# A change to a kernel

A Trainium2 kernel in Tile for eight cores. Each change is traced through the code before it is run; then its result is given, and at the end why.

## The inputs

From the reference program:

~~~python
kernel_name = 'mk_macaron_d1_jaxref_r8_6e2d94'
~~~

The reference program's inputs, by name, type and shape, before any split over the cores:

~~~text
L0_attn_x: bfloat16 [1, 2048, 128]
L0_attn_norm1_w: bfloat16 [128]
L0_attn_norm1_b: bfloat16 [128]
L0_attn_norm2_w: bfloat16 [128]
L0_attn_norm2_b: bfloat16 [128]
L0_attn_wq: bfloat16 [128, 128]
L0_attn_wk: bfloat16 [128, 128]
L0_attn_wv: bfloat16 [128, 128]
L0_attn_wo: bfloat16 [128, 128]
L0_attn_w1: bfloat16 [512, 128]
L0_attn_b1: bfloat16 [512]
L0_attn_w2: bfloat16 [128, 512]
L0_attn_b2: bfloat16 [128]
L0_attn_ls1: bfloat16 [128]
L0_attn_ls2: bfloat16 [128]
L0_ffn_Wr: bfloat16 [128, 8]
L0_ffn_Wu: bfloat16 [7, 128, 512]
L0_ffn_Wg: bfloat16 [7, 128, 512]
L0_ffn_Wd: bfloat16 [7, 512, 128]
L0_ffn_Wu_s: bfloat16 [128, 512]
L0_ffn_Wg_s: bfloat16 [128, 512]
L0_ffn_Wd_s: bfloat16 [512, 128]
~~~

## The kernel

This version passes the check below. Lines that stand in the diff are not repeated here, as marked.

~~~python
import numpy as np
import concourse.bass as bass
import concourse.tile as tile
from concourse import mybir
from concourse.kernels.custom_comms.mesh import tile_mesh_allgather_device
F = mybir.dt.float32
B = mybir.dt.bfloat16
H = mybir.dt.float16
I32 = mybir.dt.int32
ACT = mybir.ActivationFunctionType
OP = mybir.AluOpType
AX = mybir.AxisListType
EPS = 1e-5
WINDOW = 125
CAP = 64
NS = 7 * CAP
RT8 = float(np.sqrt(8.0))
def input_shard_spec():
    return {"L0_attn_x": (None, ("core_a", "core_b", "hbm"), None)}
def _consts():
    import ml_dtypes
    i = np.arange(128)
    ident = np.eye(128)
    ustrict = (i[:, None] < i[None, :]).astype(np.float64)
    rm = np.zeros((128, 128))
    for e in range(128):
        j = e % 8
        if j < 4:
            rm[e + 4, e] = -1.0
        else:
            rm[e - 4, e] = 1.0
    own = ((i[None, :] - i[:, None] >= 0) & (i[None, :] - i[:, None] < WINDOW)).astype(np.float64)
    prev = ((i[None, :] + 128 - i[:, None]) < WINDOW).astype(np.float64)
    hd = i // 8
    before = (hd // 4) * 4 + (hd % 4 + 3) % 4
    bdrot = (hd[:, None] == before[None, :]).astype(np.float64)
    c1 = np.concatenate([ident, ustrict], 1).astype(ml_dtypes.bfloat16)
# ... lines 38 to 44 stand in the diff
        t = np.arange(256) + c * 256
        f = t[None, :] * inv[i % 4][:, None]
        tab[c, :, 0:256] = np.cos(f)
        tab[c, :, 256:512] = np.sin(f)
        tab[c, :, 512:640] = prev * (1.0 if c > 0 else 0.0)
        tab[c, :, 640:642] = 1.0 if c > 0 else 0.0
    return c1, c2, cf, tab.astype(np.float16)
class K:
    pass
# ... lines 54 to 65 stand in the diff
    def __call__(self, out, lhsT, rhs, stop=False):
        self.nc.tensor.matmul(out, lhsT=lhsT, rhs=rhs, start=self.start, stop=stop, skip_group_check=True)
        self.start = False
def moe(k, src, last, hooks, warm):
    nc, tc, wp, pp, dp = k.nc, k.tc, k.wp, k.pp, k.dp
    sfx = "_m2" if last else "_m1"
# ... lines 72 to 113 stand in the diff
    warm(5 if last else 2)
    sl = dp.tile([128, 2, 8], F, name="sl" + sfx)
# ... lines 116 to 184 stand in the diff
    tok = (lambda b: slice(b, None, 2)) if last else (lambda b: slice(b * 128, (b + 1) * 128))
    y = dp.tile([128, 4, 128], B, name="y" + sfx)
    ps = dp.tile([128, 4], F, name="psl" + sfx)
    pq = pp.tile([128, 4], F, name="pq", tag="b")
    yp = pp.tile([128, 4, 128], F, name="yp", tag="b")
    acc = pp.tile([128, 2, 128], F, name="acc", tag="b")
    add = Acc(nc)
# ... lines 192 to 210 stand in the diff
                o = (i * 4 + c) * CAP
                nc.tensor.matmul(yp[i * CAP:(i + 1) * CAP, g, :], lhsT=hts[g][:, o:o + CAP], rhs=k.Wd[:, 2 * g + i, c, :], start=(c == 0), stop=(c == 3))
    def eY(g):
        w = NE[g] * CAP
        nc.scalar.activation(y[0:w, g, :], yp[0:w, g, :], ACT.Copy, scale=ps[0:w, g:g + 1])
    def eC(g):
        w = NE[g] * CAP
        for b in range(2):
# ... lines 219 to 225 stand in the diff
            ww = min(128, NS - 128 * gg)
            nc.tensor.matmul(pq[0:ww, gg:gg + 1], lhsT=P[:, b, gg * 128:gg * 128 + ww], rhs=ph[:, b:b + 1], start=(b == 0), stop=(b == 1))
# ... lines 228 to 234 stand in the diff
            add(acc[:, b, :], hs[:, c, tok(b)], k.Wd_s[:, c, :])
    if last:
        for b in range(2):
            for q in range(2):
                add(acc[64 * q:64 * q + 64, b, :], k.ident_f[:, b::2], src[:, q, :])
    else:
# ... lines 241 to 254 stand in the diff
    eC(1)
    eD(2)
    eS(3)
    eY(2)
    eC(2)
    hook("late")
    eD(3)
    eY(3)
    eC(3)
    return acc
def attention(k, x1, hooks):
    nc, tc, wp, pp, dp = k.nc, k.tc, k.wp, k.pp, k.dp
    warm = Warm(k)
    st = dp.tile([128, 2, 6], F, name="sta")
    mv = dp.tile([128, 2, 2], F, name="mva")
    for b in range(2):
        nc.vector.bn_stats(st[:, b, :], x1[:, b, :])
    for b in range(2):
        nc.vector.bn_aggr(mv[:, b, :], st[:, b, :])
    r1 = dp.tile([128, 2], F, name="r1")
    r12 = dp.tile([128, 2], F, name="r12")
    rsqrt(k, r12[:], mv[:, :, 1], EPS * EPS / (1.0 + EPS))
    rsqrt(k, r1[:], mv[:, :, 1], EPS)
    x1s = dp.tile([128, 2, 128], F, name="x1s")
    nc.vector.tensor_copy(x1s[:], x1[:])
    hooks["weights"]()
    warm(2)
    hooks["ffn"]()
    warm(3)
    zh = dp.tile([128, 2, 128], B, name="zh")
    zhp = pp.tile([128, 256], B, name="zhp", tag="b")
    hT = dp.tile([128, 256], B, name="hT")
    for b in range(2):
        nc.vector.tensor_scalar(zh[:, b, :], x1[:, b, :], mv[:, b, 0:1], r12[:, b:b + 1], OP.subtract, OP.mult)
        nc.tensor.transpose(zhp[:, b * 128:(b + 1) * 128], zh[:, b, :], k.ident)
        warm(2)
    nc.vector.tensor_scalar(hT[:], zhp[:], k.vec[:, 0:1], k.vec[:, 1:2], OP.mult, OP.add)
    zr = dp.tile([128, 2, 128], F, name="zr")
    raw = pp.tile([128, 2, 256], F, name="raw", tag="b")
    rot = pp.tile([128, 2, 256], F, name="rot", tag="b")
    for t, i in ((rot, 1), (raw, 0)):
        nc.tensor.matmul(t[:, 0, :], lhsT=k.wkT[:, i * 128:i * 128 + 128], rhs=hT[:], start=True, stop=True)
        nc.tensor.matmul(t[:, 1, :], lhsT=k.wqT[:, i * 128:i * 128 + 128], rhs=hT[:], start=True, stop=True)
    vp = pp.tile([128, 2, 128], F, name="vp", tag="b")
    for b in range(2):
        nc.tensor.matmul(vp[:, b, :], lhsT=hT[:, b * 128:(b + 1) * 128], rhs=k.wvT[:], start=True, stop=True)
    hx = k.hx
    sq = dp.tile([128, 2, 256], B, name="sq")
    trot = dp.tile([128, 2, 256], B, name="trot")
    traw = dp.tile([128, 2, 256], B, name="traw")
    kqr = dp.tile([128, 2, 256], B, name="kqr")
    kr, qr = kqr[:, 0, :], kqr[:, 1, :]
    kmx = dp.tile([128, 2], F, name="kmx")
    kq = dp.tile([128, 2], F, name="kq")
    cos = k.tab[:, 0:256].unsqueeze(1).broadcast_to([128, 2, 256])
# ... lines 310 to 393 stand in the diff
    st2 = dp.tile([128, 2, 6], F, name="st2")
    mv2 = dp.tile([128, 2, 2], F, name="mv2")
    rb = dp.tile([128, 2], F, name="rb")
    zb = dp.tile([128, 2, 128], B, name="zb")
    fps, fos = {}, {}
    xbT = dp.tile([128, 2, 128], F, name="xbT")
    def t1(qb):
        op = ops[qb]
        nc.vector.reciprocal(rd[:, qb, :], op[:, :, 8])
        nc.vector.tensor_tensor(o[:, qb, :].rearrange("p (h d) -> p h d", d=8), op[:, :, 0:8], rd[:, qb, :].unsqueeze(2).broadcast_to([128, 16, 8]), OP.mult)
        oTp = pp.tile([128, 128], B, name="oTp", tag="b")
        nc.tensor.transpose(oTp[:], o[:, qb, :], k.ident)
        return oTp
    def t2(qb, oTp):
        nc.vector.tensor_copy(oT[:, qb, :], oTp[:])
        ao = pp.tile([128, 128], F, name="ao", tag="b")
        nc.tensor.matmul(ao[:], lhsT=oT[:, qb, :], rhs=k.woT[:], start=True, stop=True)
        return ao
    def t3(qb, ao):
        nc.vector.tensor_tensor(b1[:, qb, :], ao[:], zr[:, qb, :], OP.add)
        nc.vector.bn_stats(st2[:, qb, :], b1[:, qb, :])
        nc.vector.bn_aggr(mv2[:, qb, :], st2[:, qb, :])
        rsqrt(k, rb[:, qb:qb + 1], mv2[:, qb, 1:2], EPS)
        nc.gpsimd.tensor_tensor(xb[:, qb, :], x1s[:, qb, :], b1[:, qb, :], OP.add)
    def t4(qb):
        nc.vector.tensor_scalar(zb[:, qb, :], b1[:, qb, :], mv2[:, qb, 0:1], rb[:, qb:qb + 1], OP.subtract, OP.mult)
        zbp = pp.tile([128, 128], B, name="zbp", tag="b")
        nc.tensor.transpose(zbp[:], zb[:, qb, :], k.ident)
        fp = fps[qb] = pp.tile([128, 4, 128], F, name="fp", tag="b")
        fadd = fps[qb, 0] = Acc(nc)
        for c in range(4):
            fadd(fp[:, c, :], k.b1row[0:1, c::4], k.ones[0:1, :])
        return zbp
    def t5(qb, zbp):
        nc.vector.tensor_scalar(h2T[:, qb, :], zbp[:], k.vec[:, 2:3], k.vec[:, 3:4], OP.mult, OP.add)
        for c in range(4):
            fps[qb, 0](fps[qb][:, c, :], k.w1T[:, c, :], h2T[:, qb, :], stop=True)
    def t6(qb):
# ... lines 432 to 486 stand in the diff
    k.L = pp.tile([128, 2, 8], F, name="L2", tag="b")
    def f1(qb):
        fo = fos[qb] = pp.tile([128, 128], F, name="fo", tag="b")
        nc.tensor.matmul(fo[:], lhsT=k.ones[0:1, :], rhs=k.b2s[0:1, :], start=True, stop=False)
        nc.tensor.matmul(k.L[:, qb, :], lhsT=xbT[:, qb, :], rhs=k.Wr_c[:], start=True, stop=False)
        nc.tensor.matmul(k.L[:, qb, :], lhsT=k.ones[0:1, :], rhs=k.b2r[0:1, :], start=False, stop=False)
        for c in range(4):
            nc.tensor.matmul(k.L[:, qb, :], lhsT=fT[:, qb, c, :], rhs=k.w2r[:, c, :], start=False, stop=(c == 3))
# ... lines 495 to 512 stand in the diff
    out = outs[0]
    k = K()
    k.nc, k.tc = nc, tc
    i_ = {n.replace("L0_attn_", "").replace("L0_ffn_", ""): v[:] for n, v in ins.items()}
    c1, c2, cf, tab = _consts()
    c1_d = nc.inline_tensor(c1, name="cst_1")
    c2_d = nc.inline_tensor(c2, name="cst_2")
    cf_d = nc.inline_tensor(cf, name="cst_f")
    tab_d = nc.inline_tensor(tab, name="cst_tab")
    with tc.sbuf_pool(name="w", bufs=1) as wp, tc.sbuf_pool(name="d", bufs=1) as dp, tc.psum_pool(name="ps", bufs=1) as pp0, \
            tc.manual_schedule(engines={nc.tensor.engine, nc.vector.engine, nc.scalar.engine, nc.gpsimd.engine}):
# ... lines 524 to 530 stand in the diff
        c1t = wp.tile([128, 256], B, name="c1t")
        nc.scalar.dma_start(out=c1t[:], in_=c1_d[:])
        k.ident, k.ustrict = c1t[:, 0:128], c1t[:, 128:256]
        Wr = wp.tile([128, 8], B, name="Wr")
        nc.sync.dma_start(out=Wr[:], in_=i_["Wr"])
        k.Wu_s = wp.tile([128, 512], B, name="Wu_s")
        k.Wg_s = wp.tile([128, 512], B, name="Wg_s")
        k.Wd_s = wp.tile([128, 4, 128], B, name="Wd_s")
# ... lines 539 to 547 stand in the diff
        k.Wu = wp.tile([128, 7, 512], B, name="Wu")
        k.Wg = wp.tile([128, 7, 512], B, name="Wg")
        k.Wd = wp.tile([128, 7, 4, 128], B, name="Wd")
        k.tab = wp.tile([128, 642], H, name="tab")
        c2t = wp.tile([128, 512], B, name="c2t")
        k.rm2, k.own, k.prev, k.bdrot = c2t[:, 0:128], c2t[:, 128:256], c2t[:, 256:384], c2t[:, 384:512]
        wsm = {n: wp.tile([128, 128], B, name=n + "_sb") for n in ("wk", "wq", "wv", "wo")}
        w1s = wp.tile([128, 4, 128], B, name="w1s")
# ... lines 556 to 568 stand in the diff
        pid = nc.sync.partition_id()
        nc.sync.dma_start(out=k.tab[:], in_=tab_d[bass.ds(pid, 1), :, :].rearrange("a p f -> (a p) f"))
        nc.sync.dma_start(out=wsm["wo"][:], in_=i_["wo"])
        nc.sync.dma_start(out=w2s[:], in_=i_["w2"])
        nc.sync.dma_start(out=w1s[:], in_=i_["w1"].rearrange("(p c) d -> p c d", c=4))
        gpid = nc.gpsimd.partition_id()
        k.hslot = nc.gpsimd.snap((gpid + 7) % 8)
        k.ones = wp.tile([128, 128], B, name="ones")
        nc.vector.memset(k.ones[:], 1.0)
        k.wsrc = wp.tile([128, 256], B, name="wsrc")
        nc.vector.memset(k.wsrc[:], 1.0)
        k.mhalf = wp.tile([128, 2], F, name="mhalf")
        nc.vector.memset(k.mhalf[:], -0.5)
        mcol = wp.tile([128, 128], B, name="mcol")
        nc.vector.memset(mcol[:], 1.0 / 128.0)
        k.base = wp.tile([1, 2, 8], B, name="base")
        for e in range(8):
# ... lines 586 to 591 stand in the diff
        k.Wr_hi = wp.tile([128, 8], B, name="Wr_hi")
        k.Wr_lo = wp.tile([128, 8], B, name="Wr_lo")
        k.ident_f = wp.tile([128, 128], F, name="ident_f")
        k.vec = wp.tile([128, 6], F, name="vec")
        k.wkT = wp.tile([128, 256], B, name="wkT")
        k.wqT = wp.tile([128, 256], B, name="wqT")
        k.wvT = wp.tile([128, 128], B, name="wvT")
        k.woT = wp.tile([128, 128], B, name="woT")
        k.w1T = wp.tile([128, 4, 128], B, name="w1T")
        k.w2T = wp.tile([128, 4, 128], B, name="w2T")
        k.w2r = wp.tile([128, 4, 8], B, name="w2r")
        k.b2s = wp.tile([1, 128], B, name="b2s")
        k.hx = wp.tile([128, 386], B, name="hx")
        k.every = wp.tile([128, 8, 386], B, name="every_h")
        k.hflag = wp.tile([128, 1], F, name="hflag")
        k.b2r = wp.tile([1, 8], B, name="b2rb")
        b2cs = wp.tile([128, 1], F, name="b2cs")
        w2x = wp.tile([128, 512], B, name="w2x")
        wos = wp.tile([128, 128], B, name="wos")
        def router():
# ... lines 612 to 623 stand in the diff
            nc.vector.tensor_copy(k.vec[:], vp_[:])
            nc.vector.tensor_scalar(k.vec[:, 0:1], k.vec[:, 0:1], float((1.0 + EPS) ** -0.5), None, OP.mult)
            nc.gpsimd.tensor_copy(k.ident_f[:], k.ident)
            nc.gpsimd.memset(k.hx[:, 256:258], 0.0)
            nc.gpsimd.tensor_copy(k.hx[:, 258:386], xt[:, 1, :])
            nc.gpsimd.tensor_tensor(k.b2s[:], br[:, 0, :], br[:, 1, :], OP.mult)
        def weights():
            for n, dst in (("wk", k.wkT), ("wq", k.wqT)):
                t = pp.tile([128, 256], F, name="wtp", tag="b")
                nc.tensor.matmul(t[:, 0:128], lhsT=wsm[n][:], rhs=k.ident, start=True, stop=True)
                nc.tensor.matmul(t[:, 128:256], lhsT=wsm[n][:], rhs=k.rm2, start=True, stop=True)
                nc.scalar.copy(dst[:], t[:])
            t = pp.tile([128, 128], B, name="wtp2", tag="b")
            nc.tensor.transpose(t[:], wsm["wv"][:], k.ident)
            nc.scalar.copy(k.wvT[:], t[:])
# ... lines 639 to 645 stand in the diff
                nc.tensor.transpose(t[:, c, :], w2x[:, c::4], k.ident)
            nc.scalar.copy(k.w2T[:], t[:])
            t = pp.tile([128, 4, 128], B, name="wtp3", tag="b")
            for c in range(4):
                nc.tensor.transpose(t[:, c, :], w1s[:, c, :], k.ident)
            nc.scalar.copy(k.w1T[:], t[:])
# ... lines 652 to 657 stand in the diff
                nc.tensor.matmul(t[:, c, :], lhsT=w2x[:, c::4], rhs=k.Wr_lo[:], start=False, stop=True)
            b2c = pp.tile([128, 1], F, name="b2c", tag="b")
            nc.tensor.matmul(b2c[:], lhsT=k.b2s[0:1, :], rhs=k.ones[0:1, 0:1], start=True, stop=True)
            nc.vector.tensor_copy(k.w2r[:], t[:, 0:4, :])
            nc.vector.tensor_copy(b2cs[:], b2c[:])
# ... lines 663 to 672 stand in the diff
        every = wp.tile([128, 8, 256], B, name="every")
        tile_mesh_allgather_device(tc, every[:], xo[:].rearrange("p b d -> p (b d)"), "R p f -> S p R f", replica_groups=[list(range(8))])
        nc.sync.dma_start(out=out[0].rearrange("(r p b) d -> p r (b d)", p=128, b=2), in_=every[:])
~~~

## The check

Each version is built for the chip and then run in the instruction-level simulator with its race detector on. The run must end, and the outputs must be finite and agree with the reference within bounds. A version can fail by a data race, a semaphore race, a deadlock, NaN or inf, wrong values, a read of memory that it has not written, or a refusal by the build. The simulator fills memory that was never written with NaN and refuses most reads of bytes that still belong to an earlier tile. Tile gives a tile its slot at its first write; tiles of one tag take their slots in the order in which the code first writes them, while other ready work may be reordered; a deadlock over slots is found when the kernel is built.

## Change 1, to the kernel above

~~~diff
--- before.py
+++ after.py
@@ -38,7 +38,9 @@
     c2 = np.concatenate([rm, own, prev, bdrot], 1).astype(ml_dtypes.bfloat16)
     qm = ((i[:, None] % 32) // 8 == np.arange(4)[None, :]).astype(np.float64)
     even = (qm[:, 0] + qm[:, 2])[:, None]
-    cf = np.concatenate([i[:, None], qm, even, 1.0 - even], 1).astype(np.float32)
+    c0, n0 = 75.0 * RT8 / 8.0, -1.02 / 8.0
+    odd = 1.0 - even
+    cf = np.concatenate([i[:, None], qm, even, odd, c0 * even, c0 * odd, n0 * even, n0 * odd, 0 * even + 1e-12], 1).astype(np.float32)
     inv = 1.0 / 10000.0 ** (np.arange(0, 8, 2) / 8.0)
     tab = np.zeros((8, 128, 642), np.float64)
     for c in range(8):
@@ -54,12 +56,17 @@
 def rsqrt(k, out, v, eps):
     k.nc.vector.tensor_scalar(out, v, eps, None, OP.add)
     k.nc.gpsimd.tensor_tensor(out, out, k.mhalf[:, 0:out.shape[1]], OP.pow)
+def early_stats(k, src):
+    nc = k.nc
+    nc.vector.bn_stats(k.st[:, 1, :], src[:, 1, :])
+    nc.vector.bn_aggr(k.mv[:, 1, :], k.st[:, 1, :])
+    rsqrt(k, k.r[:, 1:2], k.mv[:, 1, 1:2], EPS)
 class Warm:
     def __init__(self, k):
-        self.k, self.t = k, k.pp.tile([128, 2, 512], F, name="warm", tag="a")
+        self.k, self.t = k, k.pp.tile([128, 512], F, name="warm", tag="a")
     def __call__(self, n):
         for _ in range(n):
-            self.k.nc.tensor.matmul(self.t[:, 0, 0:256], lhsT=self.k.ones[:], rhs=self.k.wsrc[:], start=True, stop=True)
+            self.k.nc.tensor.matmul(self.t[:, 0:256], lhsT=self.k.ones[:], rhs=self.k.wsrc[:], start=True, stop=True)
 class Acc:
     def __init__(self, nc):
         self.nc, self.start = nc, True
@@ -72,42 +79,43 @@
     def hook(n):
         if n in hooks:
             hooks[n]()
-    st = dp.tile([128, 2, 6], F, name="st" + sfx)
-    mv = dp.tile([128, 2, 2], F, name="mv" + sfx)
-    r = dp.tile([128, 2], F, name="r" + sfx)
+    st, mv, r = k.st, k.mv, k.r
     z = dp.tile([128, 2, 128], B, name="z" + sfx)
     m = dp.tile([128, 2], F, name="m" + sfx)
     mb = m[:].unsqueeze(2).broadcast_to([128, 2, 8])
     oh = dp.tile([128, 2, 8], B, name="oh" + sfx)
-    def stats():
-        for b in (1, 0):
-            nc.vector.bn_stats(st[:, b, :], src[:, b, :])
-        for b in (1, 0):
-            nc.vector.bn_aggr(mv[:, b, :], st[:, b, :])
-        rsqrt(k, r[:], mv[:, :, 1], EPS)
+    def stats(b):
+        nc.vector.bn_stats(st[:, b, :], src[:, b, :])
+        nc.vector.bn_aggr(mv[:, b, :], st[:, b, :])
     def onehot():
         nc.vector.reduce_max(m[:], L[:], axis=AX.X)
         nc.vector.tensor_tensor(oh[:], L[:], mb, OP.is_ge)
+    def zb(b):
+        nc.vector.tensor_scalar(z[:, b, :], src[:, b, :], mv[:, b, 0:1], r[:, b:b + 1], OP.subtract, OP.mult)
+        nc.tensor.transpose(zp[:, b * 128:(b + 1) * 128], z[:, b, :], k.ident)
+    zp = pp.tile([128, 256], B, name="zp", tag="b")
     R = pp.tile([128, 2, 8], F, name="R", tag="b")
     nc.tensor.matmul(R[:], lhsT=k.ones[0:1, :], rhs=k.base[0:1, 0:2, :], start=True, stop=False)
     if last:
         L = k.L
         onehot()
-        stats()
+        nc.vector.bn_stats(st[:, 0, :], src[:, 0, :])
     else:
         tp = pp.tile([128, 256], B, name="tpb", tag="b")
         xT = dp.tile([128, 256], B, name="xTb")
         for b in range(2):
             nc.tensor.transpose(tp[:, b * 128:(b + 1) * 128], src[:, b, :], k.ident)
-        warm(3)
-        stats()
+        warm(2)
+        stats(0)
+        stats(1)
+        rsqrt(k, r[:], mv[:, :, 1], EPS)
         hook("router")
         nc.vector.tensor_copy(xT[:], tp[:])
         L = pp.tile([128, 2, 8], F, name="L", tag="b")
         for b in range(2):
             nc.tensor.matmul(L[:, b, :], lhsT=xT[:, b * 128:(b + 1) * 128], rhs=k.Wr_hi[:], start=True, stop=False)
             nc.tensor.matmul(L[:, b, :], lhsT=xT[:, b * 128:(b + 1) * 128], rhs=k.Wr_lo[:], start=False, stop=True)
-        warm(3)
+        warm(2)
         onehot()
     nc.tensor.matmul(R[:], lhsT=k.ustrict, rhs=oh[:], start=False, stop=False)
     nc.tensor.matmul(R[:, 1, :], lhsT=k.ones[:], rhs=oh[:, 0, :], start=False, stop=True)
@@ -116,69 +124,73 @@
     slot = dp.tile([128, 2], F, name="slot" + sfx)
     ta = dp.tile([128, 2, 8], F, name="ta" + sfx)
     tb = dp.tile([128, 2, 8], F, name="tb" + sfx)
-    nc.vector.tensor_tensor(ta[:], mb, L[:], OP.subtract)
-    if not last:
-        nc.vector.tensor_scalar(z[:, 0, :], src[:, 0, :], mv[:, 0, 0:1], r[:, 0:1], OP.subtract, OP.mult)
-    nc.vector.tensor_tensor(sl[:], oh[:], R[:], OP.mult)
-    if not last:
-        nc.vector.tensor_scalar(z[:, 1, :], src[:, 1, :], mv[:, 1, 0:1], r[:, 1:2], OP.subtract, OP.mult)
-    nc.vector.tensor_reduce(slot[:], sl[:], axis=AX.X, op=OP.add)
-    nc.gpsimd.tensor_tensor(ta[:], ta[:], r[:].unsqueeze(2).broadcast_to([128, 2, 8]), OP.mult)
     P = dp.tile([128, 2, NS], B, name="P" + sfx)
     slot_h = dp.tile([128, 2], H, name="sloth" + sfx)
-    zp = pp.tile([128, 256], B, name="zp", tag="b")
     zT = dp.tile([128, 256], B, name="zT" + sfx)
     srow = pp.tile([128, 256], F, name="srow", tag="b")
-    def zall():
+    xg = [pp.tile([128, w], F, name="xg", tag="b") for w in (4 * CAP, 3 * CAP)]
+    xs = dp.tile([128, NS], B, name="xs" + sfx)
+    def pm(lo, hi):
         for b in range(2):
-            if last:
-                nc.vector.tensor_scalar(z[:, b, :], src[:, b, :], mv[:, b, 0:1], r[:, b:b + 1], OP.subtract, OP.mult)
-            nc.tensor.transpose(zp[:, b * 128:(b + 1) * 128], z[:, b, :], k.ident)
-        nc.scalar.copy(zT[:], zp[:])
-        if not last:
-            warm(3)
-    if not last:
-        zall()
+            nc.vector.tensor_scalar(P[:, b, lo:hi], k.iota_h[:, lo:hi], slot[:, b:b + 1], None, OP.is_equal)
+    def gather(i):
+        lo, hi = ((0, 4 * CAP), (4 * CAP, NS))[i]
+        for b in range(2):
+            nc.tensor.matmul(xg[i][:], lhsT=z[:, b, :], rhs=P[:, b, lo:hi], start=(b == 0), stop=(b == 1))
+    if last:
+        nc.vector.tensor_tensor(sl[:], oh[:], R[:], OP.mult)
+        nc.vector.bn_aggr(mv[:, 0, :], st[:, 0, :])
+        nc.vector.tensor_reduce(slot[:], sl[:], axis=AX.X, op=OP.add)
+        rsqrt(k, r[:, 0:1], mv[:, 0, 1:2], EPS)
+        nc.vector.tensor_tensor(ta[:], mb, L[:], OP.subtract)
+        zb(1)
+        pm(0, 4 * CAP)
+        zb(0)
+        warm(1)
+    else:
+        zb(0)
+        nc.vector.tensor_tensor(sl[:], oh[:], R[:], OP.mult)
+        zb(1)
+        warm(2)
+        nc.vector.tensor_reduce(slot[:], sl[:], axis=AX.X, op=OP.add)
+        nc.vector.tensor_tensor(ta[:], mb, L[:], OP.subtract)
+        pm(0, 4 * CAP)
+    nc.scalar.copy(zT[:], zp[:])
+    gather(0)
+    pm(4 * CAP, NS)
+    gather(1)
+    nc.vector.tensor_copy(slot_h[:], slot[:])
+    nc.gpsimd.tensor_tensor(ta[:], ta[:], r[:].unsqueeze(2).broadcast_to([128, 2, 8]), OP.mult)
+    nc.scalar.copy(xs[:, 0:4 * CAP], xg[0][:])
     nc.scalar.activation(tb[:], ta[:], ACT.Tanh, scale=0.5)
-    nc.vector.tensor_scalar(P[:, 0, :], k.iota_h[:], slot[:, 0:1], None, OP.is_equal)
-    nc.vector.tensor_scalar(P[:, 1, :], k.iota_h[:], slot[:, 1:2], None, OP.is_equal)
-    if last:
-        zall()
-    nc.vector.tensor_copy(slot_h[:], slot[:])
+    nc.vector.tensor_copy(xs[:, 4 * CAP:], xg[1][:])
     hs = dp.tile([128, 4, 256], B, name="hs" + sfx)
     tiles = {}
     def shA(cc):
-        a = tiles["s", cc] = pp.tile([128, 2, 512], F, name="a", tag="a")
-        for half, W in ((1, k.Wg_s), (0, k.Wu_s)):
+        ag, au = tiles["s", cc] = [pp.tile([128, 512], F, name="a", tag="a") for _ in range(2)]
+        for a, W in ((ag, k.Wg_s), (au, k.Wu_s)):
             for c in range(2):
-                nc.tensor.matmul(a[:, half, c * 256:(c + 1) * 256], lhsT=W[:, 2 * cc + c::4], rhs=zT[:], start=True, stop=True)
+                nc.tensor.matmul(a[:, c * 256:(c + 1) * 256], lhsT=W[:, 2 * cc + c::4], rhs=zT[:], start=True, stop=True)
     def shS(cc):
-        a = tiles["s", cc]
+        ag, au = tiles["s", cc]
         s = dp.tile([128, 512], B, name="s" + sfx, tag="s", bufs=3)
-        nc.scalar.activation(s[:], a[:, 1, :], ACT.Silu)
-        nc.vector.scalar_tensor_tensor(hs[:, 2 * cc:2 * cc + 2, :].rearrange("p c t -> p (c t)"), s[:], 0.5, a[:, 0, :], OP.mult, OP.mult)
-    xg = pp.tile([128, NS], F, name="xg", tag="b")
-    xs = dp.tile([128, NS], B, name="xs" + sfx)
-    for b in range(2):
-        nc.tensor.matmul(xg[:], lhsT=z[:, b, :], rhs=P[:, b, :], start=(b == 0), stop=(b == 1))
+        nc.scalar.activation(s[:], ag[:], ACT.Silu)
+        nc.vector.scalar_tensor_tensor(hs[:, 2 * cc:2 * cc + 2, :].rearrange("p c t -> p (c t)"), s[:], 0.5, au[:], OP.mult, OP.mult)
     shA(0)
-    nc.scalar.copy(xs[:, 0:4 * CAP], xg[:, 0:4 * CAP])
-    nc.vector.tensor_copy(xs[:, 4 * CAP:], xg[:, 4 * CAP:])
     nc.gpsimd.tensor_scalar(ta[:], tb[:], 1.0, None, OP.add)
     nc.gpsimd.tensor_scalar(tb[:], tb[:], -1.0, 1.0, OP.mult, OP.add)
     nc.vector.reciprocal(ta[:], ta[:])
     nc.gpsimd.tensor_tensor(ta[:], ta[:], tb[:], OP.mult)
-    p = dp.tile([128, 2], F, name="p" + sfx)
-    nc.vector.tensor_reduce(p[:], ta[:], axis=AX.X, op=OP.add)
-    ph = dp.tile([128, 2], H, name="ph" + sfx)
-    with nc.allow_low_precision(reason="weight of a bf16 operand"):
-        nc.vector.reciprocal(ph[:], p[:])
-    hook("small")
     shS(0)
     shA(1)
     for b in range(2):
         nc.tensor.matmul(srow[:, b * 128:(b + 1) * 128], lhsT=slot_h[:, b:b + 1].broadcast_to([128, 128]), rhs=k.ident, start=True, stop=True)
+    p = dp.tile([128, 2], F, name="p" + sfx)
+    nc.vector.tensor_reduce(p[:], ta[:], axis=AX.X, op=OP.add)
     shS(1)
+    ph = dp.tile([128, 2], H, name="ph" + sfx)
+    with nc.allow_low_precision(reason="weight of a bf16 operand"):
+        nc.vector.reciprocal(ph[:], p[:])
     srow_h = dp.tile([128, 256], H, name="srowh" + sfx)
     nc.vector.tensor_copy(srow_h[:], srow[:])
     PT = dp.tile([128, 4, 256], B, name="PT" + sfx)
@@ -192,19 +204,19 @@
     hts = {}
     NE = (2, 2, 2, 1)
     def eA(g):
-        a = tiles["e", g] = pp.tile([128, 2, 512], F, name="a", tag="a")
-        for half, W in ((1, k.Wg), (0, k.Wu)):
+        ag, au = tiles["e", g] = [pp.tile([128, 512], F, name="a", tag="a") for _ in range(2)]
+        for a, W in ((ag, k.Wg), (au, k.Wu)):
             for i in range(NE[g]):
                 e = 2 * g + i
                 for c in range(4):
                     o = (i * 4 + c) * CAP
-                    nc.tensor.matmul(a[:, half, o:o + CAP], lhsT=W[:, e, c::4], rhs=xs[:, e * CAP:(e + 1) * CAP], start=True, stop=True)
+                    nc.tensor.matmul(a[:, o:o + CAP], lhsT=W[:, e, c::4], rhs=xs[:, e * CAP:(e + 1) * CAP], start=True, stop=True)
     def eS(g):
-        a, w = tiles["e", g], NE[g] * CAP
+        (ag, au), w = tiles["e", g], NE[g] * CAP
         s = dp.tile([128, 512], B, name="s" + sfx, tag="s", bufs=3)
-        nc.scalar.activation(s[:, 0:4 * w], a[:, 1, 0:4 * w], ACT.Silu)
+        nc.scalar.activation(s[:, 0:4 * w], ag[:, 0:4 * w], ACT.Silu)
         h = hts[g] = dp.tile([128, 512], B, name="h" + sfx, tag="h", bufs=3)
-        nc.vector.tensor_tensor(h[:, 0:4 * w], s[:, 0:4 * w], a[:, 0, 0:4 * w], OP.mult)
+        nc.vector.tensor_tensor(h[:, 0:4 * w], s[:, 0:4 * w], au[:, 0:4 * w], OP.mult)
     def eD(g):
         for i in range(NE[g]):
             for c in range(4):
@@ -219,7 +231,8 @@
             add(acc[:, b, :], PT[0:w, g, tok(b)], y[0:w, g, :], stop=(g == 3))
     def ePT(g):
         w = NE[g] * CAP
-        nc.vector.tensor_scalar(PT[0:w, g, :], srow_h[0:w, :], float(g * 128), k.iota_p[0:w, 0:1], OP.subtract, OP.is_equal)
+        eng = nc.gpsimd if g else nc.vector
+        eng.tensor_scalar(PT[0:w, g, :], srow_h[0:w, :], float(g * 128), k.iota_p[0:w, 0:1], OP.subtract, OP.is_equal)
     eA(0)
     for gg in range(4):
         for b in range(2):
@@ -228,7 +241,8 @@
     eS(0)
     nc.vector.tensor_copy(ps[:, 0:3], pq[:, 0:3])
     nc.vector.tensor_copy(ps[0:64, 3:4], pq[0:64, 3:4])
-    ePT(0)
+    for g in range(4):
+        ePT(g)
     eA(1)
     for b in range(2):
         for c in range(4):
@@ -241,14 +255,11 @@
         add(acc[:], k.ident, src[:])
     eD(0)
     eS(1)
-    ePT(1)
     eY(0)
     eA(2)
     eD(1)
     eC(0)
     eS(2)
-    ePT(2)
-    ePT(3)
     eY(1)
     eA(3)
     hook("prep")
@@ -310,84 +321,78 @@
     sin = k.tab[:, 256:512].unsqueeze(1).broadcast_to([128, 2, 256])
     nc.vector.tensor_tensor(trot[:], rot[:], sin, OP.mult)
     nc.scalar.activation(sq[:], raw[:], ACT.Square)
+    nc.vector.tensor_copy(k.hflag[:], k.tab[:, 640:641])
     knqn = pp.tile([128, 2, 2, 128], F, name="knqn", tag="b")
     kn, qn = knqn[:, 0], knqn[:, 1]
     nc.tensor.matmul(knqn[:], lhsT=k.bdrot, rhs=sq[:], start=True, stop=True)
     warm(6)
     nc.scalar.copy(hx[:, 128:256], vp[:, 1, :])
     nc.vector.tensor_tensor(traw[:], raw[:], cos, OP.mult)
-    nc.vector.reduce_max(kmx[:], kn, axis=AX.X)
-    nc.vector.tensor_tensor(kq[:, 1:2], kmx[:, 0:1], kmx[:, 1:2], OP.max)
+    nc.vector.reduce_max(kq[:, 1:2], kn.rearrange("p a b -> p (a b)"), axis=AX.X)
     km = dp.tile([128, 4, 3, 128], B, name="km")
     va = dp.tile([128, 3, 16, 9], B, name="va")
     nc.gpsimd.memset(va[:, :, :, 8:9], 1.0)
     qm = dp.tile([128, 2, 2, 128], B, name="qm")
     bnd = dp.tile([128, 2, 128], F, name="bnd")
-    nm = dp.tile([128, 2, 128], B, name="nm")
     def shift_a(qb):
-        nc.vector.tensor_scalar(bnd[:, qb, :], qn[:, qb, :], kq[:, qb:qb + 1], 1e-12, OP.mult, OP.add)
-        nc.scalar.activation(bnd[:, qb, :], bnd[:, qb, :], ACT.Ln)
+        nc.scalar.activation(bnd[:, qb, :], qn[:, qb, :], ACT.Ln, scale=kq[:, qb:qb + 1], bias=k.tiny[:, 0:1])
         nc.scalar.activation(bnd[:, qb, :], bnd[:, qb, :], ACT.Exp, scale=0.5)
-    def shift_b(qb):
-        for q, mk in ((0, k.meven), (1, k.modd)):
-            nc.gpsimd.tensor_scalar(qm[:, qb, q, :], qr[:, qb * 128:qb * 128 + 128], mk, None, OP.mult)
+    def shift_b(qb, q, eng):
+        eng.tensor_scalar(qm[:, qb, q, :], qr[:, qb * 128:qb * 128 + 128], (k.meven, k.modd)[q], (k.codd, k.ceven)[q], OP.mult, OP.add)
     def shift_c(qb):
-        nc.vector.tensor_scalar(nm[:, qb, :], bnd[:, qb, :], -1.02 / 8.0, 75.0 * RT8 / 8.0, OP.mult, OP.add)
-        for q, mk in ((0, k.modd), (1, k.meven)):
-            nc.vector.scalar_tensor_tensor(qm[:, qb, q, :], nm[:, qb, :], mk, qm[:, qb, q, :], OP.mult, OP.add)
+        for q, mk in ((0, k.nodd), (1, k.neven)):
+            nc.vector.scalar_tensor_tensor(qm[:, qb, q, :], bnd[:, qb, :], mk, qm[:, qb, q, :], OP.mult, OP.add)
     kr2 = kr.rearrange("p (b t) -> p b t", b=2)
     def qmk(j):
         j = j % 4
         return k.qmask[:, j:j + 1]
     shift_a(1)
-    nc.vector.tensor_tensor(kqr[:], traw[:], trot[:], OP.add)
-    shift_b(1)
-    shift_b(0)
-    nc.scalar.copy(hx[:, 0:128], kr[:, 128:256])
-    nc.scalar.copy(hx[:, 256:257], kmx[:, 1:2])
+    nc.vector.tensor_tensor(qr, traw[:, 1, :], trot[:, 1, :], OP.add)
+    nc.vector.tensor_tensor(kr, traw[:, 0, :], trot[:, 0, :], OP.add)
+    shift_b(1, 0, nc.gpsimd)
+    shift_b(1, 1, nc.vector)
+    nc.vector.tensor_scalar(km[:, 0, 1:3, :], kr2, qmk(0), qmk(1), OP.mult, OP.add)
+    nc.scalar.activation(km[:, 2, 1:3, :], kr2, ACT.Identity, bias=qmk(3), scale=qmk(2))
+    nc.vector.tensor_scalar(km[:, 1, 1:3, :], kr2, qmk(1), qmk(2), OP.mult, OP.add)
+    nc.scalar.activation(km[:, 3, 1:3, :], kr2, ACT.Identity, bias=qmk(0), scale=qmk(3))
+    shift_c(1)
+    nc.vector.reduce_max(kmx[:], kn, axis=AX.X)
+    nc.gpsimd.tensor_copy(hx[:, 0:128], kr[:, 128:256])
+    nc.vector.tensor_copy(hx[:, 256:257], kmx[:, 1:2])
+    nc.vector.tensor_copy(va[:, 1:3, :, 0:8], vp[:].rearrange("p b (h d) -> p b h d", d=8))
     tile_mesh_allgather_device(tc, k.every[:], hx[:], "R p f -> S p R f", replica_groups=[list(range(8))])
-    for j in (2, 3):
-        nc.scalar.activation(km[:, j, 1:3, :], kr2, ACT.Identity, bias=qmk(j + 1), scale=qmk(j))
-    for j in (0, 1):
-        nc.vector.tensor_scalar(km[:, j, 1:3, :], kr2, qmk(j), qmk(j + 1), OP.mult, OP.add)
-    shift_c(1)
-    nc.vector.tensor_copy(va[:, 1:3, :, 0:8], vp[:].rearrange("p b (h d) -> p b h d", d=8))
-    for b in range(2):
+    halo = lambda a, b: k.every[:, bass.ds(k.hslot, 1), a:b].rearrange("p a f -> p (a f)")
+    nc.gpsimd.tensor_tensor(kq[:, 0:1], halo(256, 257), k.hflag[:], OP.mult)
+    for j in range(4):
+        nc.gpsimd.tensor_scalar(km[:, j, 0, :], halo(0, 128), qmk(j), qmk(j + 1), OP.mult, OP.add)
+    nc.gpsimd.tensor_copy(va[:, 0, :, 0:8], halo(128, 256).rearrange("p (h d) -> p h d", d=8))
+    for b in (1, 0):
         nc.gpsimd.tensor_scalar(zr[:, b, :], x1s[:, b, :], mv[:, b, 0:1], r1[:, b:b + 1], OP.subtract, OP.mult)
-    halo = lambda a, b: k.every[:, bass.ds(k.hslot, 1), a:b].rearrange("p a f -> p (a f)")
-    def halo_pool():
-        for j in range(4):
-            nc.gpsimd.tensor_scalar(km[:, j, 0, :], halo(0, 128), qmk(j), qmk(j + 1), OP.mult, OP.add)
-        nc.gpsimd.tensor_copy(va[:, 0, :, 0:8], halo(128, 256).rearrange("p (h d) -> p h d", d=8))
-        nc.gpsimd.tensor_tensor(kq[:, 0:1], halo(256, 257), k.hflag[:], OP.mult)
-    halo_pool()
     b1 = dp.tile([128, 2, 128], F, name="bb1")
     xb = dp.tile([128, 2, 128], F, name="xb")
     h2T = dp.tile([128, 2, 128], B, name="h2T")
-    chunks = [(1, 1, 0), (1, 1, 1), (1, 2, 0), (1, 2, 1), (0, 1, 0), (0, 1, 1), (0, 0, 0), (0, 0, 1)]
+    chunks = [(qb, kb, g) for qb, kb in ((1, 1), (1, 2), (0, 1), (0, 0)) for g in range(4)]
     sc, Pt, ops, opa = {}, {}, {}, {}
     def cS(c):
-        qb, kb, gh = chunks[c]
-        s = sc[c] = pp.tile([128, 2, 512], F, name="s", tag="a")
-        for gi in range(2):
-            g = gh * 2 + gi
-            for j in range(4):
-                nc.tensor.matmul(s[:, gi, j * 128:(j + 1) * 128], lhsT=km[32 * g:32 * g + 32, j, kb, :],
-                                 rhs=qm[32 * g:32 * g + 32, qb, j % 2, :], start=True, stop=True)
+        qb, kb, g = chunks[c]
+        s = sc[c] = pp.tile([128, 512], F, name="s", tag="a")
+        for j in range(4):
+            nc.tensor.matmul(s[:, j * 128:(j + 1) * 128], lhsT=km[32 * g:32 * g + 32, j, kb, :],
+                             rhs=qm[32 * g:32 * g + 32, qb, j % 2, :], start=True, stop=True)
     def cE(c):
-        P = Pt[c] = dp.tile([128, 8, 128], B, name="Pa", tag="Pa", bufs=4)
-        nc.scalar.activation(P[:].rearrange("p h q -> p (h q)"), sc[c][:].rearrange("p a b -> p (a b)"), ACT.Exp, scale=1.0 / RT8)
+        P = Pt[c] = dp.tile([128, 4, 128], B, name="Pa", tag="Pa", bufs=6)
+        nc.scalar.activation(P[:].rearrange("p h q -> p (h q)"), sc[c][:], ACT.Exp, scale=1.0 / RT8)
     def cM(c):
-        qb, kb, gh = chunks[c]
+        qb, kb, g = chunks[c]
         mask = k.own if kb == qb + 1 else (k.tab[:, 512:640] if qb == 0 else k.prev)
-        nc.vector.tensor_tensor(Pt[c][:], Pt[c][:], mask.unsqueeze(1).broadcast_to([128, 8, 128]), OP.mult)
+        nc.vector.tensor_tensor(Pt[c][:], Pt[c][:], mask.unsqueeze(1).broadcast_to([128, 4, 128]), OP.mult)
     def cV(c):
-        qb, kb, gh = chunks[c]
+        qb, kb, g = chunks[c]
         if qb not in ops:
             ops[qb] = pp.tile([128, 16, 9], F, name="op", tag="b")
             opa[qb] = Acc(nc)
-        for h in range(8):
-            opa[qb](ops[qb][:, gh * 8 + h, :], Pt[c][:, h, :], va[:, kb, gh * 8 + h, :], stop=(c % 4 >= 2))
+        for h in range(4):
+            opa[qb](ops[qb][:, g * 4 + h, :], Pt[c][:, h, :], va[:, kb, g * 4 + h, :], stop=(c % 8 >= 4))
     rd = dp.tile([128, 2, 16], F, name="rd")
     o = dp.tile([128, 2, 128], B, name="o")
     oT = dp.tile([128, 2, 128], B, name="oT")
@@ -432,55 +437,48 @@
         xbp = pp.tile([128, 128], F, name="xbp", tag="b")
         nc.tensor.transpose(xbp[:], xb[:, qb, :], k.ident_f[:])
         nc.vector.tensor_copy(xbT[:, qb, :], xbp[:])
-    warm(4)
-    cS(0)
-    cS(1)
-    cE(0)
-    cM(0)
-    cE(1)
-    cS(2)
-    cV(0)
-    cM(1)
-    cE(2)
-    cS(3)
-    cV(1)
-    nc.vector.tensor_tensor(kq[:, 0:1], kq[:, 0:1], kmx[:, 0:1], OP.max)
-    shift_a(0)
-    cM(2)
-    cE(3)
-    shift_c(0)
-    cS(4)
-    cV(2)
-    cM(3)
-    cS(5)
-    cV(3)
-    cE(4)
-    oTp = t1(1)
-    cM(4)
-    cE(5)
-    cS(6)
-    ao = t2(1, oTp)
-    cV(4)
-    cM(5)
-    t3(1, ao)
-    cE(6)
-    cS(7)
-    cV(5)
-    cM(6)
-    cE(7)
+    warm(3)
+    for c in range(4):
+        cS(c)
+    st_ = {}
+    def step(c):
+        if c == 3:
+            nc.vector.tensor_tensor(kq[:, 0:1], kq[:, 0:1], kmx[:, 0:1], OP.max)
+            for q in range(2):
+                shift_b(0, q, nc.vector)
+        elif c == 4:
+            shift_a(0)
+        elif c == 5:
+            shift_c(0)
+        elif c == 6:
+            hooks["router2"]()
+        elif c == 9:
+            st_["oTp"] = t1(1)
+        elif c == 10:
+            st_["ao"] = t2(1, st_["oTp"])
+        elif c == 11:
+            t3(1, st_["ao"])
+        elif c == 13:
+            st_["zbp"] = t4(1)
+        elif c == 14:
+            t5(1, st_["zbp"])
+    for c in range(16):
+        cE(c)
+        cM(c)
+        if c + 4 < 16:
+            cS(c + 4)
+        if c:
+            cV(c - 1)
+        step(c)
     nc.scalar.preload_act_table(ACT.Gelu)
-    zbp = t4(1)
+    cV(15)
     warm = Warm(k)
-    cV(6)
-    cM(7)
-    t5(1, zbp)
-    cV(7)
     oTp = t1(0)
+    warm(1)
+    ao = t2(0, oTp)
     warm(2)
-    ao = t2(0, oTp)
+    t3(0, ao)
     t6(1)
-    warm(3)
-    t3(0, ao)
     fT = dp.tile([128, 2, 4, 128], B, name="fT")
     nc.scalar.activation(fT[:, 1], fps[1][:], ACT.Gelu)
     x2 = dp.tile([128, 2, 128], F, name="x2")
@@ -495,18 +493,17 @@
         for c in range(4):
             nc.tensor.matmul(fo[:], lhsT=fT[:, qb, c, :], rhs=k.w2T[:, c, :], start=False, stop=(c == 3))
     f1(1)
-    warm(2)
     zbp = t4(0)
     nc.vector.tensor_tensor(x2[:, 1, :], fos[1][:], xb[:, 1, :], OP.add)
-    warm(2)
     t5(0, zbp)
     t6(0)
-    warm(4)
+    warm(2)
     nc.scalar.activation(fT[:, 0], fps[0][:], ACT.Gelu)
     nc.scalar.preload_act_table(ACT.Silu)
+    k.pre(x2)
     f1(0)
     nc.vector.tensor_tensor(x2[:, 0, :], fos[0][:], xb[:, 0, :], OP.add)
-    warm(4)
+    warm(2)
     return x2, warm
 def kernel(tc, ins, outs):
     nc = tc.nc
@@ -524,7 +521,7 @@
         k.wp, k.dp = wp, dp
         class PP:
             def tile(self, shape, dt, name, tag):
-                return pp0.tile(shape, dt, name=name, tag=tag, bufs=2 if tag == "a" else 4)
+                return pp0.tile(shape, dt, name=name, tag=tag, bufs=4)
         k.pp = pp = PP()
         xt = wp.tile([128, 2, 128], B, name="xt")
         nc.sync.dma_start(out=xt[:], in_=i_["x"][0].rearrange("(b p) d -> p b d", p=128))
@@ -539,9 +536,10 @@
         nc.scalar.dma_start(out=k.Wg_s[:], in_=i_["Wg_s"])
         nc.sync.dma_start(out=k.Wu_s[:], in_=i_["Wu_s"])
         nc.scalar.preload_act_table(ACT.Silu)
-        cft = wp.tile([128, 7], F, name="cft")
+        cft = wp.tile([128, 12], F, name="cft")
         nc.gpsimd.dma_start(out=cft[:], in_=cf_d[:])
         k.iota_p, k.qmask, k.meven, k.modd = cft[:, 0:1], cft[:, 1:5], cft[:, 5:6], cft[:, 6:7]
+        k.ceven, k.codd, k.neven, k.nodd, k.tiny = (cft[:, 7 + j:8 + j] for j in range(5))
         vrow = wp.tile([6, 128], B, name="vrow")
         k.b1row = wp.tile([1, 512], B, name="b1row")
         br = wp.tile([1, 2, 128], B, name="br")
@@ -556,13 +554,23 @@
         w2s = wp.tile([128, 512], B, name="w2s")
         def load_experts(lo, hi):
             nc.sync.dma_start(out=k.Wg[:, lo:hi, :], in_=i_["Wg"][lo:hi].rearrange("e p f -> p e f"))
+            small()
             nc.sync.dma_start(out=k.Wu[:, lo:hi, :], in_=i_["Wu"][lo:hi].rearrange("e p f -> p e f"))
+            small()
             nc.sync.dma_start(out=k.Wd[:, lo:hi, :, :], in_=i_["Wd"][lo:hi].rearrange("e (p c) d -> p e c d", c=4))
+        smalls = [(vrow[j:j + 1, :], n) for j, n in enumerate(["norm1_w", "norm1_b", "norm2_w", "norm2_b", "ls1", "ls2"])]
+        smalls += [(k.b1row[:], "b1"), (br[:, 0, :], "b2"), (br[:, 1, :], "ls2")]
+        def small():
+            if smalls:
+                dst, n = smalls.pop(0)
+                nc.sync.dma_start(out=dst, in_=i_[n].unsqueeze(0))
         load_experts(0, 2)
         nc.sync.dma_start(out=k.Wd_s[:], in_=i_["Wd_s"].rearrange("(p c) d -> p c d", c=4))
         load_experts(2, 4)
         load_experts(4, 6)
         load_experts(6, 7)
+        while smalls:
+            small()
         nc.sync.dma_start(out=c2t[:], in_=c2_d[:])
         for n in ("wk", "wq", "wv"):
             nc.sync.dma_start(out=wsm[n][:], in_=i_[n])
@@ -586,6 +594,8 @@
             nc.vector.memset(k.base[:, :, e:e + 1], float(CAP * e) if e < 7 else 16384.0)
         k.iota_h = wp.tile([128, NS], H, name="iota_h")
         nc.gpsimd.iota(k.iota_h[:], pattern=[[1, NS]], base=0, channel_multiplier=0, allow_small_or_imprecise_dtypes=True)
+        warm = Warm(k)
+        warm(8)
         wm = pp.tile([128, 8], F, name="wm", tag="b")
         nc.tensor.matmul(wm[:], lhsT=mcol[:], rhs=Wr[:], start=True, stop=True)
         k.Wr_c = wp.tile([128, 8], F, name="Wr_c")
@@ -612,12 +622,6 @@
             nc.vector.tensor_tensor(k.Wr_c[:], Wr[:], wm[:], OP.subtract)
             nc.vector.tensor_copy(k.Wr_hi[:], k.Wr_c[:])
             nc.vector.tensor_tensor(k.Wr_lo[:], k.Wr_c[:], k.Wr_hi[:], OP.subtract)
-        def small():
-            for j, n in enumerate(["norm1_w", "norm1_b", "norm2_w", "norm2_b", "ls1", "ls2"]):
-                nc.gpsimd.dma_start(out=vrow[j:j + 1, :], in_=i_[n].unsqueeze(0))
-            nc.gpsimd.dma_start(out=k.b1row[:], in_=i_["b1"].unsqueeze(0))
-            nc.gpsimd.dma_start(out=br[:, 0, :], in_=i_["b2"].unsqueeze(0))
-            nc.gpsimd.dma_start(out=br[:, 1, :], in_=i_["ls2"].unsqueeze(0))
         def prep():
             vp_ = pp.tile([128, 6], B, name="vecp", tag="b")
             nc.tensor.transpose(vp_[:], vrow[:], k.ident[0:6, 0:6])
@@ -639,7 +643,6 @@
             nc.scalar.preload_act_table_set("natural_log_exp_and_others")
             nc.vector.tensor_scalar(w2x[:], w2s[:], k.vec[:, 5:6], None, OP.mult)
             nc.vector.tensor_scalar(wos[:], wsm["wo"][:], k.vec[:, 4:5], None, OP.mult)
-            nc.vector.tensor_copy(k.hflag[:], k.tab[:, 640:641])
         def ffn():
             t = pp.tile([128, 4, 128], B, name="wtp4", tag="b")
             for c in range(4):
@@ -652,6 +655,7 @@
             t = pp.tile([128, 128], B, name="wtp5", tag="b")
             nc.tensor.transpose(t[:], wos[:], k.ident)
             nc.scalar.copy(k.woT[:], t[:])
+        def router2():
             t = pp.tile([128, 6, 8], F, name="w2rp", tag="b")
             for c in range(4):
                 nc.tensor.matmul(t[:, c, :], lhsT=w2x[:, c::4], rhs=k.Wr_hi[:], start=True, stop=False)
@@ -663,10 +667,17 @@
             b2p = pp.tile([1, 8], F, name="b2p", tag="b")
             nc.tensor.matmul(b2p[:], lhsT=b2cs[:], rhs=k.Wr_c[:], start=True, stop=True)
             nc.vector.tensor_copy(k.b2r[:], b2p[:])
-        warm = Warm(k)
-        warm(10)
-        x1 = moe(k, xt, False, {"router": router, "small": small, "prep": prep}, warm)
-        x2, warm = attention(k, x1, {"weights": weights, "ffn": ffn})
+        def ln_tiles(sfx):
+            k.st = dp.tile([128, 2, 6], F, name="st" + sfx)
+            k.mv = dp.tile([128, 2, 2], F, name="mv" + sfx)
+            k.r = dp.tile([128, 2], F, name="r" + sfx)
+        def pre(x2):
+            ln_tiles("_m2")
+            early_stats(k, x2)
+        k.pre = pre
+        ln_tiles("_m1")
+        x1 = moe(k, xt, False, {"router": router, "prep": prep}, warm)
+        x2, warm = attention(k, x1, {"weights": weights, "ffn": ffn, "router2": router2})
         acc = moe(k, x2, True, {}, warm)
         xo = dp.tile([128, 2, 128], B, name="xob")
         nc.vector.tensor_copy(xo[:], acc[:])
~~~

### Trace

1. Hunks in order.
 - `cf` grows from 7 to 12 columns.
 - `early_stats` is added. `Warm` becomes one bank, `[128,512]`.
 - moe: statistics tiles come from `k.st/mv/r`; `zb`, `pm` and `gather` are split; `xg` becomes two tiles of tag "b".
 - `shA`/`eA` use two one-bank "a" tiles each instead of one two-bank tile.
 - `ePT(1..3)` moves to gpsimd and earlier.
 - Attention: new `shift_a/b/c`, the `km` and `hx` order, halo on gpsimd, 16 chunks of one bank, `Pa` bufs 6, a loop with `step(c)`.
 - The tail has fewer warms and calls `k.pre`.
 - Kernel: bufs 4 for both tags, `cft` width 12, the `smalls` DMAs on sync, `router2`, `ln_tiles`.

2. `cf` columns: 1 + 4 + 1 + 1 = 7, then `c0*even`, `c0*odd`, `n0*even`, `n0*odd`, tiny = 12. The unpack `cft[:, 7 + j:8 + j]` gives ceven 7, codd 8, neven 9, nodd 10, tiny 11. Names and columns agree, and the DMA shape is `[128,12]` on both sides.

3. PSUM space. Before: 2 two-bank "a" slots plus 4 "b" = 8 banks. After: 4 + 4 = 8 banks. The Trainium skill gives 8 banks per partition, so it fits exactly. `[128,512]` F is 2 KiB, one bank.

4. Tag "a" slots in moe. Warm holds one, shA(0) takes two, and shA(1) needs two with only one untouched. Is warm released? Its last use, `warm(2)` (or `warm(1)` when last), precedes `gather(0)`, so its bank is free. eA(0) takes the shA(0) banks after `shS(0)`; eA(1) those of shS(1); eA(2) follows eS(0) and eS(1); eA(3) follows eS(2). Every reader is coded before the reuse.

5. Tag "b" slots by first write in moe 1: wm, R, tp, L, zp, xg0, xg1, srow, pq, acc, yp, vecp. zp needs wm, read in `router`. xg0 needs tp, read by the `xT` copy. xg1 needs R, read by `sl`. srow needs L, last read by `ta[:], mb, L[:]`. pq needs zp, read by `zT`. acc and yp need xg0 and xg1, both copied to `xs`. No cycle forms.

6. Tag "b" in attention. rot, raw, vp, knqn fill four; knqn stays until `shift_a(0)` at c=4. op(1) at c=1 takes rot's bank. At c=6 `router2` needs up to three banks: op(1) is the only long holder, as `va` has read vp and c=4 has released knqn. At c=9 op(0) and oTp fit; zbp and fp(1) come at c=13 beside op(0). Tail: fo(1), L, zbp, fp(0) are four, with fp(1) read by the Gelu before them. moe 2: L, R, zp and a spare, then xg after `sl` and `ta`. No cycle on the printed lines.

7. moe statistics when last. `zb(1)` reads `mv[:, 1]` and `r[:, 1:2]`: who writes them? `k.pre(x2)` calls `ln_tiles("_m2")` and then `early_stats`, after `x2[:, 1, :]` is added. moe takes the same tiles by `st, mv, r = k.st, k.mv, k.r`. Half 0 is written by `bn_stats`, `bn_aggr` and `rsqrt` before `zb(0)`. All of `r` is written before `ta * r`.

8. Gather: ranges 0:256 and 256:448. `pm` fills `P[:, b, lo:hi]` for both b before each `gather`. `xs` is filled in the same two ranges. Each group has its own bank, so no start flag disturbs the other.

9. `ePT` on gpsimd: operands `PT`, `srow_h` and `iota_p` are all SBUF, so the rule that GpSimd cannot reach PSUM is not touched. Whether subtract then is_equal is accepted there, the Trainium skill does not say. All four run before the first `eC`.

10. DMAs: eight `small()` calls come from four `load_experts` calls, and the ninth from `while smalls`. `vrow`, `b1row` and `br` exist beforehand; `prep` reads `vrow` and `br` later, and `t4` reads `b1row`.

11. Shift algebra. Before: qm0 = q·even + odd·(n0·bnd + c0). Now `shift_b` gives q·even + codd, and `shift_c` adds bnd·nodd. Parity agrees: q=0 takes codd and nodd. `shift_a` computes ln(kq·qn + tiny) then exp(0.5·), the same square root. The full qm therefore needs both `shift_b` and `shift_c`.

12. Order for qb=1: `shift_a(1)`, `shift_b(1, ...)` twice, and `shift_c(1)` all stand before the first `cS`. Good.

13. Order for qb=0. Chunks run 0–3 (1,1), 4–7 (1,2), 8–11 (0,1), 12–15 (0,0). The loop body issues `cS(c + 4)` and only then `step(c)`.
 - c=0: cE(0), cM(0), cS(4).
 - c=3: cS(7), cV(2), step: the kq max, then `shift_b(0, q, nc.vector)`.
 - c=4: cE(4), cM(4), **cS(8)**, cV(3), step: `shift_a(0)`.
 - c=5: cE(5), cM(5), **cS(9)**, cV(4), step: `shift_c(0)`.
 - c=6: cS(10). c=11: cS(15). c=15: no cS.
 
 Is qm for qb=0 complete when cS(8) reads it? chunks[8] is (0,1,0), and it reads `qm[32 * g:32 * g + 32, qb, j % 2, :]` with qb=0. The bytes were written at c=3, so they are finite, but `shift_c(0)` is traced after both cS(8) and cS(9). Dependencies follow code order, so `shift_c(0)` waits for these readers. Both chunks use scores lacking the n0·bnd term, on every schedule.

14. Consequence. Groups g=0 and g=1 are heads 0–7 of block 0. Their kb=1 scores carry only the constant 75, while chunks 12 and 13 (kb=0, the halo) carry 75 − 1.02·bound/RT8-type shifts. `cV` accumulates both into the same `ops[0]` together with the ones column, and `t1(0)` divides by that sum. A shift cancels only if it is equal for all keys of a query; here halo keys lose a factor exp(−shift). On cores 1 to 7 the halo weights are wrong for half the heads; on core 0 the halo is masked, so the shift cancels. In the former code `shift_c(0)` stood before `cS(4)`, the first qb=0 chunk.

15. Could it be NaN instead? The unshifted exponent is 75 + s, and fp32/bf16 overflows near 88, so s above about 13 would give inf. Input scales are not printed. Moderate scores stay finite. The size of the error also depends on those scales and on `ls1`, folded into `wos`.

16. Remaining places. `Pa` bufs 6: cE(c) needs cV(c−6), issued at iteration c−5. `hflag` is written by vector before gpsimd reads it. kmx is reduced before the `hx` copy and before c=3. `va[:, 0]` and `km[..., 0, :]` are written before cS(12) and cV(12). `b2r` is written before `f1` reads it.

17. Weighing. Slots, banks and new operands hold on the printed lines, with gpsimd is_equal the one unverified operand. The certain fault is cS(8) and cS(9) running ahead of `shift_c(0)`: ordered, written memory with stale contents, so no race and no unwritten read. Wrong values are expected, with overflow to inf if scores are large, and a small chance that the error stays within bounds.

Verdict before the run: it gives wrong values (chance of passing: 9 in 100).

### Result

The version produced NaN or inf.

~~~text
concourse.bass_interp.WorkerFailure: Worker process crashed during simulation: 1 (exit code 1), 2 (exit code 1), 3 (exit code 1), 4 (exit code 1), 5 (exit code 1), 6 (exit code 1), 7 (exit code 1), 8 (exit code 1)
Worker 1 raised bass_rust.NonfiniteError: dt.float32@s_689_set:[[512, 128], [1, 512]]_acted has 4618 nonfinite elements, 7.0465087890625%
(The other workers' errors are in this exception's `raised`, and on stderr.)
~~~

## Trying a fix

Steps 13 and 15 found it: the scores tile `s`, here `s_689` with 512 columns, gives 4618 nonfinite values after the `Exp` of `cE`, likely chunk 8 or 9. The 75 stands unshifted. `shift_c(0)` and its inputs must precede `cS(8)`; moving them keeps the four-chunk lead.

~~~diff
--- before.py
+++ after.py
@@ -443,11 +443,11 @@
     st_ = {}
     def step(c):
-        if c == 3:
+        if c == 1:
             nc.vector.tensor_tensor(kq[:, 0:1], kq[:, 0:1], kmx[:, 0:1], OP.max)
             for q in range(2):
                 shift_b(0, q, nc.vector)
-        elif c == 4:
+        elif c == 2:
             shift_a(0)
-        elif c == 5:
+        elif c == 3:
             shift_c(0)
         elif c == 6:
~~~

The maximum and `shift_b` now run at c=1, `shift_a(0)` at c=2 and `shift_c(0)` at c=3, all before `cS(8)` at c=4, so every block-0 score carries its bound. Vector and scalar meet the halo wait earlier, but its producers are already issued. The order of first writes in both PSUM tags is unchanged and `knqn` is released sooner. The later tail was never reached in the simulator and could hide a second fault. Chance of passing: 85 in 100.

The patched version passed the check.

The pass confirms that the nonfinite values came from the shift's late place; it does not show which of chunks 8 and 9 overflowed, and the patched version was not run on a chip. The patch cures the fault and keeps the one-bank chunks and the four-chunk lead. Its price is that the first wait of the vector engine for the halo now stands at c=1 instead of c=3. By the order of the code, a lead of two chunks would also put `shift_c(0)` at c=5 before `cS(8)` at c=6, but a lead of three would not; neither was run.

## Why change 1 failed

A read does not wait for writes that stand after it in the code, and the `Exp` stays finite only if its input already holds the bound. Before the change the old lead kept `shift_c(0)` ahead of the first block-0 scores. A chip would be harmed too (not run): the same traced order omits the bound, so half the heads of block 0 get scores on a different shift or overflowed, whatever the checker says.

The trace in hindsight. Step 13 found the fault exactly. The wrong verdict came from steps 15 and 17. Step 15 worked out that "s above about 13 would give inf", and then leaned on "Moderate scores stay finite". That is true of moderate scores, but nothing printed shows that these scores are moderate. The headroom over 75 is only about 13.7, each chunk computes 65536 scores with masked pairs included, and one overflow is enough. The existence of `bnd`, `kq` and a 1.02 margin shows that the kernel guards against large scores. Even masked overflow does not vanish: `cM` multiplies by the mask afterwards, and inf times 0 is NaN.

Step 14's remark that on core 0 "the shift cancels" holds only while nothing overflows; workers 1 to 8 all crashed. The input scale is not printed, so the choice between inf and wrong values was a weighing, but the printed constants tilted it to inf. The patched version's pass showed no second fault.

To carry over. When a software pipeline's lead changes, list for each prefetched chunk the iteration that issues its matmul and the iteration that finishes its operand. If the missing step is an exponent's stabilising shift, compare the remaining constant with the overflow limit near 88.7 before forecasting finite values.
